# A change to a kernel

A Trainium2 kernel in Tile. Each change is traced through the code before it is run; then its result is given, and at the end why.

## The inputs

From the reference program:

~~~python
kernel_name = 'mk_macaron_d1_jaxref_r8_a7ddfe'
_drawn_inputs = setup_inputs
def setup_inputs(seed: int=0):
    np.random.seed(seed)
    _w = jnp.asarray
    def _L0_attn_setup():
        import jax, jax.numpy as jnp
        import numpy as np
        H = 32
        DN = 128
        DR = 64
        DV = 128
        DQ = DN + DR
        HID = 512
        NEG_INF = -1e+30
        key = jax.random.key(seed)
        k0, k1, k2, k3 = jax.random.split(key, 4)
        B, S = (4, 128)
        hidden_states = jax.random.normal(k0, (B, S, HID), dtype=jnp.float32)
        wq = jax.random.normal(k1, (HID, H * DQ), dtype=jnp.float32) * 0.02
        wkv = jax.random.normal(k2, (HID, H * (DN + DV) + DR), dtype=jnp.float32) * 0.02
        wo = jax.random.normal(k3, (H * DV, HID), dtype=jnp.float32) * 0.02
        return {'hidden_states': hidden_states, 'wq': wq, 'wkv': wkv, 'wo': wo}
    _L0_attn_in = _L0_attn_setup()
    def _L0_ffn_setup():
        import jax, jax.numpy as jnp
        import numpy as np
        BATCH, SEQ, D = (2, 256, 512)
        K, TOPK, RANK = (64, 16, 16)
        ALPHA = 32.0
        SCALING = ALPHA / RANK
        key = jax.random.key(seed)
        k1, k2, k3, k4 = jax.random.split(key, 4)
        x = jax.random.normal(k1, (BATCH, SEQ, D), dtype=jnp.float32)
        A = jax.random.normal(k2, (K, RANK, D), dtype=jnp.float32) * 0.02
        B = jax.random.normal(k3, (K, D, RANK), dtype=jnp.float32) * 0.02
        Wr = jax.random.normal(k4, (K, D), dtype=jnp.float32) * 0.02
        return {'x': x, 'A': A, 'B': B, 'Wr': Wr}
    _L0_ffn_in = _L0_ffn_setup()
    _d = {'L0_attn_hidden_states': _L0_attn_in['hidden_states'], 'L0_attn_wq': _L0_attn_in['wq'], 'L0_attn_wkv': _L0_attn_in['wkv'], 'L0_attn_wo': _L0_attn_in['wo'], 'L0_ffn_A': _L0_ffn_in['A'], 'L0_ffn_B': _L0_ffn_in['B'], 'L0_ffn_Wr': _L0_ffn_in['Wr']}
    _x0 = _d['L0_attn_hidden_states']
    _d['L0_attn_hidden_states'] = jax.random.normal(jax.random.fold_in(jax.random.key(seed), 1), (4, 256, 512), dtype=_x0.dtype)
    del _x0
    return _d
def setup_inputs(seed=0):
    import zlib
    import numpy as np
    out = dict(_drawn_inputs(seed))
    spreads = {}
    factors = {'L0_attn_wq': 4.189, 'L0_ffn_A': 2.73, 'L0_ffn_Wr': 2.896}
    for name, (base, spread) in spreads.items():
        noise = np.random.default_rng([zlib.crc32(name.encode()), seed]).standard_normal(out[name].shape)
        drawn = base * np.exp(spread * noise) if base else spread * noise
        out[name] = jnp.asarray(drawn.astype(out[name].dtype))
    for name, factor in factors.items():
        out[name] = (out[name] * factor).astype(out[name].dtype)
    return out
~~~

## The kernel

This version passes the check below.

~~~python
from contextlib import ExitStack
import concourse.bass as bass
import concourse.tile as tile
from concourse import mybir
from concourse._compat import with_exitstack
from concourse.masks import make_identity
F32 = mybir.dt.float32
AF = mybir.ActivationFunctionType
ALU = mybir.AluOpType
AX = mybir.AxisListType
P = 128
B, S, D = 4, 256, 512
N = B * S
NT = N // P
DC = D // P
H, DN, DR, DV = 32, 128, 64, 128
DQ = DN + DR
HG = 2
NG = H // HG
E, R = 64, 16
KR = E * R
KC = KR // P
SCALE = DQ ** -0.5
EPS = 1e-5
MASKED = -1e30
TAKEN = -3e38
@with_exitstack
def macaron_kernel(
    ctx: ExitStack,
    tc: tile.TileContext,
    x_in: bass.AP,
    wq: bass.AP,
    wkv: bass.AP,
    wo: bass.AP,
    a_t: bass.AP,
    b_t: bass.AP,
    wr_t: bass.AP,
    out: bass.AP,
):
    nc = tc.nc
    const = ctx.enter_context(tc.tile_pool(name="const", bufs=1))
    small = ctx.enter_context(tc.tile_pool(name="small", bufs=4))
    xscope = ctx.enter_context(ExitStack())
    xpool = xscope.enter_context(tc.tile_pool(name="xop", bufs=1))
    vpool = xscope.enter_context(tc.tile_pool(name="wv", bufs=1))
    ps_mm = ctx.enter_context(tc.tile_pool(name="ps_mm", bufs=5, space=bass.MemoryType.PSUM))
    ps_s = ctx.enter_context(tc.tile_pool(name="ps_s", bufs=1, space=bass.MemoryType.PSUM))
    ps_t = ctx.enter_context(tc.tile_pool(name="ps_t", bufs=2, space=bass.MemoryType.PSUM))
    x = const.tile([P, NT, D], F32, tag="x", name="x")
    def load_x(ts):
        for t in ts:
            nc.sync.dma_start(x[:, t, :], x_in[t * P : (t + 1) * P, :])
    load_x((0, 1))
    wr_sb = const.tile([P, DC, E], F32, tag="wr", name="wr_sb")
    nc.sync.dma_start(wr_sb, wr_t.rearrange("(c p) e -> p c e", p=P))
    ident = const.tile([P, P], F32, tag="ident", name="ident")
    make_identity(nc, ident)
    eps = const.tile([P, 1], F32, tag="eps", name="eps")
    nc.gpsimd.memset(eps, EPS)
    warm = const.tile([P, 1], F32, tag="warm", name="warm")
    nc.scalar.activation(warm, eps, AF.Sqrt)
    zeros = const.tile([P, P], F32, tag="zeros", name="zeros")
    nc.vector.memset(zeros, 0.0)
    idle = ps_s.tile([P, 512], F32, tag="s", name="idle")
    for _ in range(14):
        nc.tensor.matmul(idle[:, 0:P], lhsT=zeros, rhs=zeros, start=True, stop=True)
    mask = const.tile([P, 3, P], F32, tag="mask", name="mask")
    nc.gpsimd.memset(mask, 0.0)
    for blk in (0, 2):
        nc.gpsimd.affine_select(
            out=mask[:, blk, :],
            in_=mask[:, blk, :],
            compare_op=ALU.is_ge,
            fill=MASKED,
            base=0,
            pattern=[[-1, P]],
            channel_multiplier=1,
        )
    mask_f = mask.rearrange("p b k -> p (b k)")
    def norm_stats(ts, name):
        n = len(ts)
        mv = small.tile([P, n, 2], F32, tag="mv", name=f"mv_{name}")
        for j, t in enumerate(ts):
            st = small.tile([P, nc.vector.BN_STATS_DIM], F32, tag="st", name=f"st_{name}_{t}")
            tc.keep_in_program_order(nc.vector.bn_stats(out=st, in_=x[:, t, :]))
            nc.vector.bn_aggr(out=mv[:, j, :], in_=st)
        std = small.tile([P, n], F32, tag="std", name=f"std_{name}")
        nc.scalar.activation(std, mv[:, :, 1], AF.Sqrt, bias=eps)
        minus = small.tile([P, n], F32, tag="minus", name=f"minus_{name}")
        nc.scalar.mul(minus, mv[:, :, 0], -1.0)
        rstd = small.tile([P, n], F32, tag="rstd", name=f"rstd_{name}")
        nc.vector.reciprocal(rstd, std)
        bias = small.tile([P, n], F32, tag="bias", name=f"bias_{name}")
        for j in range(n):
            nc.scalar.mul(bias[:, j : j + 1], minus[:, j : j + 1], rstd[:, j : j + 1])
        return [(rstd[:, j : j + 1], bias[:, j : j + 1]) for j in range(n)]
    def normed(pool, ts, name):
        made = []
        for t, (rstd, bias) in zip(ts, norm_stats(ts, f"{name}_{ts[0]}")):
            xn = pool.tile([P, D], F32, tag="xn", name=f"xn_{name}_{t}")
            nc.scalar.activation(xn, x[:, t, :], AF.Identity, bias=bias, scale=rstd)
            made.append(xn)
        return made
    def transposed(xn, dst, name):
        pt = ps_t.tile([P, DC, P], F32, tag="pt", name=f"ptx_{name}")
        for c in range(DC):
            nc.tensor.transpose(pt[:, c, :], xn[:, c * P : (c + 1) * P], ident)
        nc.scalar.copy(dst, pt if dst.ndim == 3 else pt.rearrange("p (o c) k -> p o c k", o=2))
        return pt
    STEPS = (
        ("M1", 0, True, (0,)),
        ("M2", 2, True, (5,)),
        ("M6", 0, False, (2,)),
        ("M5", 1, True, (1,)),
        ("M7", 0, False, (4,)),
        ("M3", 1, False, (3,)),
        ("M4", 0, False, (6,)),
    )
    STEPS_LATE = (
        ("M1", 0, True, (0,)),
        ("M2", 2, True, (5,)),
        ("M3", 3, True, (2,)),
        ("M5", 1, True, (3, 7)),
        ("M6", 0, False, (3,)),
        ("M7", 0, False, (4,)),
        ("M4", 0, False, (6,)),
    )
    READS = (
        (0, 0, 0), (1, 1, 0), (0, 1, 0), (0, 1, 1), (1, 1, 1), (0, 0, 1), (1, 0, 0), (1, 1, 2)
    )
    LAST = (3, 4, 5, 6)
    def left_sums(eng, s, a11, a12, a21, a22, *of):
        s3 = s[3] if len(s) > 3 else a21
        r11, r12, r21, r22 = of or (a11, a12, a21, a22)
        eng.tensor_tensor(s[0], r21, r22, ALU.add)
        eng.tensor_tensor(s[1], s[0], r11, ALU.subtract)
        eng.tensor_tensor(s[2], r12, s[1], ALU.subtract)
        eng.tensor_tensor(s3, r11, r21, ALU.subtract)
        return {"M1": a11, "M2": a12, "M3": s[2], "M4": a22, "M5": s[0], "M6": s[1], "M7": s3}
    def right_sums(eng, t, b11, b12, b21, b22, late=None):
        late = late or eng
        eng.tensor_tensor(b12, b12, b11, ALU.subtract)
        eng.tensor_tensor(t[0], b22, b12, ALU.subtract)
        late.tensor_tensor(t[1], t[0], b11, ALU.subtract)
        late.tensor_tensor(t[2], b21, t[0], ALU.subtract)
        return {"M1": b11, "M2": b21, "M3": b22, "M4": t[2], "M5": b12, "M6": t[0], "M7": t[1]}
    def seven(product, read, name, steps=STEPS):
        banks = {}
        for m, b, first, reads in steps:
            if first:
                banks[b] = ps_mm.tile([P, 512], F32, tag="mm", name=f"{name}_{b}")
            product(m, banks[b], first)
            for r in reads:
                read(r, banks[b])
            yield
    def take(steps, n):
        for _ in range(n):
            next(steps, None)
    def load_experts(scope, name, side, eng, between=None):
        pool = scope.enter_context(
            tc.tile_pool(name=f"{name}_w", bufs=1, side=side, reuse_waits="tile")
        )
        b_sb = pool.tile([P, KC, D], F32, tag="b", name=f"b_{name}")
        bt = pool.tile([P, 3, 4, 256], F32, tag="bt", name=f"bt_{name}")
        a_sb = pool.tile([P, DC, KR], F32, tag="a", name=f"a_{name}")
        at = pool.tile([P, 3, 2, 512], F32, tag="at", name=f"at_{name}")
        a_v = a_t.rearrange("(c p) k -> p c k", p=P)
        b_v = b_t.rearrange("(c p) d -> p c d", p=P)
        def a_block(k, n):
            return slice(2 * k, 2 * k + 2), slice(512 * n, 512 * n + 512)
        def b_block(k, n):
            return slice(4 * k, 4 * k + 4), slice(256 * n, 256 * n + 256)
        for kn in ((0, 0), (1, 0), (1, 1), (0, 1)):
            c, e = a_block(*kn)
            nc.sync.dma_start(a_sb[:, c, e], a_v[:, c, e])
        if between is not None:
            between()
        for k in range(2):
            c = slice(4 * k, 4 * k + 4)
            nc.sync.dma_start(b_sb[:, c, :], b_v[:, c, :])
        every = [(k, n) for k in range(2) for n in range(2)]
        a_of = [a_sb[(slice(None), *a_block(*kn))] for kn in every]
        b_of = [b_sb[(slice(None), *b_block(*kn))] for kn in every]
        return (
            lambda: right_sums(eng, [at[:, i] for i in range(3)], *a_of, late=nc.gpsimd),
            lambda: right_sums(nc.gpsimd, [bt[:, i] for i in range(3)], *b_of),
        )
    def ffn(name, pairs, a_sums, b_sums, after, late):
        with ExitStack() as scope:
            work = scope.enter_context(
                tc.tile_pool(name=f"{name}_work", bufs=2, side="right", reuse_waits="tile")
            )
            def gates(n, ps):
                sc = work.tile([P, E], F32, tag="sc", name=f"sc_{n}")
                nc.vector.tensor_copy(sc, ps[:, 0:E])
                top = work.tile([P, 8], F32, tag="top", name=f"top_{n}")
                nc.vector.max(out=top, in_=sc)
                left = work.tile([P, E], F32, tag="left", name=f"left_{n}")
                nc.vector.match_replace(
                    out=left, in_to_replace=top, in_values=sc, imm_value=TAKEN
                )
                top2 = work.tile([P, 8], F32, tag="top2", name=f"top2_{n}")
                nc.vector.max(out=top2, in_=left)
                left2 = work.tile([P, E], F32, tag="left2", name=f"left2_{n}")
                nc.vector.match_replace(
                    out=left2, in_to_replace=top2, in_values=left, imm_value=TAKEN
                )
                nmax = work.tile([P, 1], F32, tag="nmax", name=f"nmax_{n}")
                nc.vector.tensor_scalar_mul(nmax, top[:, 0:1], -1.0)
                ex = ps[:, E : 2 * E]
                nc.scalar.activation(ex, sc, AF.Exp, bias=nmax)
                gate = work.tile([P, E], F32, tag="gate", name=f"gate_{n}", bufs=4)
                den = work.tile([P, 1], F32, tag="den", name=f"den_{n}")
                nc.vector.scalar_tensor_tensor(
                    gate, left2, TAKEN, ex, ALU.is_equal, ALU.mult, accum_out=den
                )
                rden = work.tile([P, 1], F32, tag="rden", name=f"rden_{n}")
                nc.vector.reciprocal(rden, den)
                nc.scalar.mul(gate, gate, rden)
                return gate
            def prepare(pair):
                n = f"{name}_{pair[0]}"
                tokens = normed(work, pair, name)
                yield
                xt = work.tile([P, 2, DC, P], F32, tag="fxT", name=f"fxT_{n}")
                pt = [transposed(tokens[i], xt[:, i], f"{name}_{t}") for i, t in enumerate(pair)]
                xs = work.tile([P, 4, 2, P], F32, tag="fxs", name=f"fxs_{n}")
                left = left_sums(
                    nc.vector,
                    [xs[:, i] for i in range(4)],
                    *(xt[:, i, k : k + 2] for i in range(2) for k in (0, 2)),
                    pt[0][:, 0:2],
                    pt[0][:, 2:4],
                    xt[:, 1, 0:2],
                    pt[1][:, 2:4],
                )
                lefts.append(left)
                yield
                gate = []
                for i, t in enumerate(pair):
                    ps = ps_mm.tile([P, 512], F32, tag="mm", name=f"pr_{name}_{t}")
                    for c in range(DC):
                        nc.tensor.matmul(
                            ps[:, :E],
                            lhsT=xt[:, i, c, :],
                            rhs=wr_sb[:, c, :],
                            start=(c == 0),
                            stop=(c == DC - 1),
                        )
                    gate.append(gates(f"{name}_{t}", ps))
                gated_by.append(gate)
            def hidden(pair, left, hgs):
                n = f"{name}_{pair[0]}"
                hg = hgs[pair] = work.tile([P, 2, KR], F32, tag="hg", name=f"hg_{n}")
                def product(m, ps, first):
                    for c in range(2):
                        nc.tensor.matmul(
                            ps,
                            lhsT=left[m][:, c, :],
                            rhs=a_right[m][:, c, :],
                            start=first and c == 0,
                            stop=c == 1,
                            skip_group_check=True,
                        )
                def read(r, ps):
                    i, j, adds = READS[r]
                    to = hg[:, i, j * 512 : (j + 1) * 512]
                    if adds == 1:
                        nc.vector.tensor_tensor(to, to, ps, ALU.add)
                    elif adds:
                        nc.vector.tensor_copy(to, ps)
                    else:
                        nc.scalar.copy(to, ps)
                steps = STEPS_LATE if late and pair == pairs[0] else STEPS
                yield from seven(product, read, f"ph_{n}", steps)
            def gated(hg, gate):
                ek = E // 2
                for j in range(2):
                    for i in range(2):
                        to = hg[:, i, j * 512 : (j + 1) * 512].rearrange("p (e r) -> p e r", r=R)
                        nc.gpsimd.tensor_tensor(
                            to,
                            to,
                            gate[i][:, j * ek : (j + 1) * ek].unsqueeze(2).to_broadcast([P, ek, R]),
                            ALU.mult,
                        )
            def turned(pair, hg):
                n = f"{name}_{pair[0]}"
                hgT = work.tile([P, 2, KC, P], F32, tag="hgT", name=f"hgT_{n}")
                hs = work.tile([P, 3, 4, P], F32, tag="hs", name=f"hs_{n}", bufs=1)
                s1, s2, s4 = (hs[:, i] for i in range(3))
                a11, a12, a21, a22 = (hgT[:, i, j : j + 4] for i in range(2) for j in (0, 4))
                for i, j in ((1, 0), (1, 1), (0, 0), (0, 1)):
                    pt = ps_t.tile([P, 4, P], F32, tag="pt", name=f"pth_{n}_{i}_{j}")
                    for c in range(4):
                        cc = j * 4 + c
                        nc.tensor.transpose(pt[:, c, :], hg[:, i, cc * P : (cc + 1) * P], ident)
                    nc.scalar.copy(hgT[:, i, j * 4 : j * 4 + 4, :], pt)
                    if (i, j) == (1, 1):
                        nc.vector.tensor_tensor(s1, a21, pt, ALU.add)
                    elif (i, j) == (0, 0):
                        nc.vector.tensor_tensor(s2, s1, pt, ALU.subtract)
                        nc.vector.tensor_tensor(a21, pt, a21, ALU.subtract)
                    elif (i, j) == (0, 1):
                        nc.vector.tensor_tensor(s4, pt, s2, ALU.subtract)
                return {
                    "M1": a11, "M2": a12, "M3": s4, "M4": a22, "M5": s1, "M6": s2, "M7": a21
                }
            def back(pair, left, b_right):
                n = f"{name}_{pair[0]}"
                def product(m, ps, first):
                    for c in range(4):
                        nc.tensor.matmul(
                            ps[:, 0:256],
                            lhsT=left[m][:, c, :],
                            rhs=b_right[m][:, c, :],
                            start=first and c == 0,
                            stop=c == 3,
                            skip_group_check=True,
                        )
                def read(r, ps):
                    i, j, _ = READS[r]
                    to = x[:, pair[i], j * 256 : (j + 1) * 256]
                    nc.vector.tensor_tensor(to, to, ps[:, 0:256], ALU.add)
                yield from seven(product, read, f"po_{n}")
            n = len(pairs)
            hgs, lefts, gated_by = {}, [], []
            tokens = prepare(pairs[0])
            take(tokens, 1)
            yield
            take(tokens, 2)
            a_right = a_sums()
            for u in range(n + 1):
                hid = hidden(pairs[u], lefts[u], hgs) if u < n else iter(())
                tokens = prepare(pairs[u + 1]) if u + 1 < n else iter(())
                take(hid, 1)
                take(tokens, 1)
                take(hid, 2)
                take(tokens, 1)
                take(hid, 1)
                take(tokens, 1)
                if 1 < u < n:
                    after(work, pairs[u - 2])
                if u > 0:
                    left = turned(pairs[u - 1], hgs[pairs[u - 1]])
                take(hid, 3)
                if u < n:
                    gated(hgs[pairs[u]], gated_by[u])
                if u == 0:
                    b_right = b_sums()
                if u > 0:
                    steps = back(pairs[u - 1], left, b_right)
                    take(steps, 4)
                    if u == n:
                        after(work, pairs[u - 2])
                    take(steps, 4)
            after(work, pairs[n - 1])
    wq_v = wq.rearrange("(c p) (h e) -> p c h e", p=P, e=DQ)
    wk_v = wkv[:, : H * DN].rearrange("(c p) (h e) -> p c h e", p=P, e=DN)
    wv_v = wkv[:, H * DN : H * (DN + DV)].rearrange("(c p) (h e) -> p c h e", p=P, e=DV)
    wo_v = wo.rearrange("(h p) d -> p h d", p=P)
    OUTER = {"M1": 0, "M2": 1, "M7": 2, "M4": 3, "M5": 4, "M6": 5, "M3": 6}
    INNER = {"M1": 0, "M2": 1, "M4": 3, "M5": 4, "M6": 5, "M3": 6, "M7": 7}
    xop = xpool.tile([P, 7, 8, S], F32, tag="xop", name="xop")
    def inner_sums(lo, hi):
        o = slice(lo, hi)
        left_sums(nc.vector, [xop[:, o, i] for i in range(4, 8)], *(xop[:, o, i] for i in range(4)))
    def norm_pair(work, pair):
        half, a = divmod(pair[0] // 2, 2)
        sl = slice(2 * a, 2 * a + 2)
        for i, xn in enumerate(normed(work, pair, "a")):
            dst = xop[:, 2 * half : 2 * half + 2, sl, i * P : (i + 1) * P]
            transposed(xn, dst, f"a_{pair[i]}")
        if half:
            left_sums(
                nc.vector, [xop[:, 4 + i, sl] for i in range(3)], *(xop[:, i, sl] for i in range(4))
            )
        elif a:
            inner_sums(0, 2)
    raw, rights, outs = {}, {}, {}
    def load(kind, p):
        if p >= NG:
            return
        pool = opool if kind == "o" else vpool
        w = pool.tile([P, HG, 512], F32, tag="w", name=f"w{kind}_{p}", bufs=2)
        if kind == "o":
            nc.sync.dma_start(w, wo_v[:, p * HG : (p + 1) * HG, :])
        else:
            for j in range(HG):
                nc.sync.dma_start(
                    w[:, j, :].rearrange("p (c e) -> p c e", c=DC), wv_v[:, :, p * HG + j]
                )
        raw[kind, p] = w
    def sums_of(kind, p):
        if p >= NG:
            return
        w = raw[kind, p]
        pool = opool if kind == "o" else vpool
        t = pool.tile([P, 3, 256], F32, tag="t", name=f"t{kind}_{p}", bufs=2 if kind == "o" else 1)
        if kind == "o":
            b = [w[:, k, n * 256 : (n + 1) * 256] for k in range(2) for n in range(2)]
        else:
            b = [w[:, n, k * 256 : (k + 1) * 256] for k in range(2) for n in range(2)]
        rights[kind, p] = right_sums(nc.gpsimd, [t[:, i, :] for i in range(3)], *b)
    def load_qk(p):
        if p >= NG:
            return
        w = {
            m: qkpool.tile([P, 7, P], F32, tag="w", name=f"wqk_{p}_{m}", bufs=8)
            for m in ("M1", "M5", "M2", "M6", "M7", "M3", "M4")
        }
        for m, k, n in (("M1", 0, 0), ("M5", 0, 1), ("M2", 1, 0), ("M3", 1, 1)):
            for i, view in enumerate((wq_v, wk_v)):
                nc.sync.dma_start(
                    w[m][:, i : i + 3 : 2], view[:, 2 * k : 2 * k + 2, p * HG + n, 0:DN]
                )
        right_sums(
            nc.gpsimd,
            [w[m][:, 0:4] for m in ("M6", "M7", "M4")],
            *(w[m][:, 0:4] for m in ("M1", "M5", "M2", "M3")),
        )
        rights["qk", p] = {
            m: right_sums(
                nc.gpsimd,
                [t[:, i] for i in range(4, 7)],
                *(t[:, i] for i in range(4)),
            )
            for m, t in w.items()
        }
    with ExitStack() as scope:
        experts = load_experts(
            scope, "f1", "right", nc.vector, lambda: load_x(range(2, NT))
        )
        load("v", 0)
        for _ in ffn(
            "f1", [(t, t + 1) for t in range(0, NT, 2)], *experts, after=norm_pair, late=True
        ):
            pass
    def right_pool(scope, name):
        return scope.enter_context(
            tc.tile_pool(name=name, bufs=2, side="right", reuse_waits="tile")
        )
    qkpool = right_pool(ctx, "wqk")
    hold = right_pool(ctx, "hold")
    opool = right_pool(ctx, "wo")
    attention = ExitStack()
    work = right_pool(attention, "work")
    pairs = right_pool(attention, "pairs")
    qks, vs, attns = {}, {}, {}
    BLOCK = ((0, 3), (1, 2))
    def chain(*parts):
        for part in parts:
            yield from part
    def make_qk(p):
        if p >= NG:
            return
        right = rights["qk", p]
        dst = qks[p] = pairs.tile([P, 4, 2, 512], F32, tag="qk", name=f"qk_{p}")
        def part(blocks, r):
            i, j, _ = READS[r]
            return dst[:, blocks, j, i * S : (i + 1) * S]
        def stage(ms, read, name):
            def product(n, ps, first):
                for i, m in enumerate(ms):
                    nc.tensor.matmul(
                        ps[:, i * S : (i + 1) * S],
                        lhsT=right[m][n],
                        rhs=xop[:, OUTER[m], INNER[n]],
                        start=first and i == 0,
                        stop=True,
                        skip_group_check=True,
                    )
            def read_all(r, ps):
                read(r, ps[:, 0 : len(ms) * S].rearrange("p (m s) -> p m s", s=S))
            yield from seven(product, read_all, f"pqk_{p}_{name}")
        def fresh(blocks):
            def read(r, ps):
                to = part(blocks, r)
                if READS[r][2]:
                    nc.vector.tensor_tensor(to, to, ps, ALU.add)
                else:
                    nc.scalar.copy(to, ps)
            return read
        def branch(blocks, into=None):
            def read(r, ps):
                to = part(blocks, r)
                of = to if READS[r][2] else part(slice(1, 2), r).to_broadcast(to.shape)
                nc.vector.tensor_tensor(to, of, ps, ALU.add)
                done(r, into)
            return read
        def onto(blocks, into=None):
            def read(r, ps):
                to = part(blocks, r)
                nc.vector.tensor_tensor(to, to, ps, ALU.add)
                done(r, into)
            return read
        def done(r, into):
            if into is not None and r in LAST:
                to, a, b = (part(slice(k, k + 1), r) for k in (into, 1, 2))
                nc.gpsimd.tensor_tensor(to, a, b, ALU.add)
        if p > 0:
            yield from stage(("M1", "M5"), fresh(slice(1, 3)), "a")
            yield from stage(("M2", "M6"), branch(slice(0, 2), 3), "b")
        else:
            nc.gpsimd.memset(dst[:, 2], 0.0)
            yield from stage(("M1",), fresh(slice(1, 2)), "m")
            yield from stage(("M2",), branch(slice(0, 1)), "n")
            yield from stage(("M6", "M5"), onto(slice(1, 3), 3), "a")
        yield from stage(("M7", "M3"), onto(slice(1, 4, 2), 2), "c")
        if p > 0:
            sums_of("v", p + 1)
        load_qk(p + 1)
        yield from stage(("M4",), onto(slice(1, 2)), "d")
    def make_v(p):
        if p >= NG:
            return
        right = rights["v", p]
        dst = vs[p] = pairs.tile([P, NT, HG, DV], F32, tag="v", name=f"v_{p}")
        def product(m, ps, first):
            for t in range(4):
                for c in range(2):
                    nc.tensor.matmul(
                        ps[:, t * P : (t + 1) * P],
                        lhsT=xop[:, OUTER[m], t // 2 * 2 + c, t % 2 * P : (t % 2 + 1) * P],
                        rhs=right[m][:, c * P : (c + 1) * P],
                        start=first and t == 0 and c == 0,
                        stop=c == 1,
                        skip_group_check=True,
                    )
        def read(r, ps):
            i, j, adds = READS[r]
            to = dst[:, i * 4 : (i + 1) * 4, j, :]
            of = ps.rearrange("p (t e) -> p t e", t=4)
            if adds:
                nc.vector.tensor_tensor(to, to, of, ALU.add)
            else:
                nc.scalar.copy(to, of)
        for i, _ in enumerate(seven(product, read, f"pv_{p}")):
            if i == 6 and p > 0:
                load("v", p + 1)
            yield
    def out_sums(p, engs):
        a = attns[p]
        s = hold.tile([P, 3, 512], F32, tag="so", name=f"so_{p}", bufs=1)
        n = 512 // len(engs)
        for k, eng in enumerate(engs):
            left_sums(
                eng,
                [s[:, i, k * n : (k + 1) * n] for i in range(3)],
                *(a[:, j, o + k * n : o + (k + 1) * n] for o in (0, 512) for j in range(2)),
            )
        outs[p] = {
            "M1": a[:, 0, 0:512],
            "M2": a[:, 1, 0:512],
            "M3": s[:, 2],
            "M4": a[:, 1, 512:1024],
            "M5": s[:, 0],
            "M6": s[:, 1],
            "M7": a[:, 0, 512:1024],
        }
    def project(p, u):
        right = rights["o", p]
        def product(m, ps, first):
            for tt in range(2):
                nc.tensor.matmul(
                    ps[:, tt * 256 : (tt + 1) * 256],
                    lhsT=outs[p][m][:, (2 * u + tt) * P : (2 * u + tt + 1) * P],
                    rhs=right[m],
                    start=first and tt == 0,
                    stop=True,
                    skip_group_check=True,
                )
        def read(r, ps):
            i, j, _ = READS[r]
            to = x[:, i * 4 + 2 * u : i * 4 + 2 * u + 2, j * 256 : (j + 1) * 256]
            nc.vector.tensor_tensor(to, to, ps.rearrange("p (t d) -> p t d", t=2), ALU.add)
        yield from seven(product, read, f"po_{p}_{u}")
    def probs(h, b):
        n = f"{h}_{b}"
        p, j = divmod(h, HG)
        half, a = divmod(b, 2)
        qT, kT = (qks[p][:, BLOCK[half][j], i, a * S : (a + 1) * S] for i in range(2))
        ps = ps_s.tile([P, 512], F32, tag="s", name=f"ps_{n}")
        nc.tensor.matmul(ps[:, 0:P], lhsT=qT[:, 0:P], rhs=kT[:, 0:P], start=True, stop=True)
        nc.tensor.matmul(ps[:, P : 3 * P], lhsT=qT[:, P : 2 * P], rhs=kT, start=True, stop=True)
        s = work.tile([P, 3 * P], F32, tag="s", name=f"s_{n}", bufs=3)
        least = small.tile([P, 2], F32, tag="least", name=f"least_{n}")
        den = small.tile([P, 2], F32, tag="aden", name=f"aden_{n}")
        rden = small.tile([P, 2], F32, tag="arden", name=f"arden_{n}")
        parts = (slice(0, P), slice(P, 3 * P))
        for i, cols in enumerate(parts):
            nc.vector.tensor_tensor_reduce(
                out=s[:, cols],
                in0=ps[:, cols],
                in1=mask_f[:, cols],
                scale=-SCALE,
                scalar=-TAKEN,
                op0=ALU.add,
                op1=ALU.min,
                accum_out=least[:, i : i + 1],
            )
        for i, cols in enumerate(parts):
            nc.scalar.activation(
                s[:, cols],
                s[:, cols],
                AF.Exp,
                bias=least[:, i : i + 1],
                scale=-1.0,
                accum_out=den[:, i : i + 1],
            )
        nc.vector.reciprocal(rden, den)
        for i, cols in enumerate(parts):
            nc.scalar.mul(s[:, cols], s[:, cols], rden[:, i : i + 1])
        return s
    def attend(h, b, pr):
        n = f"{h}_{b}"
        p, j = divmod(h, HG)
        if p not in attns:
            attns[p] = hold.tile([P, HG, N], F32, tag="attn", name=f"attn_{p}")
        pt = ps_t.tile([P, 4, P], F32, tag="pt", name=f"ptp_{n}")
        for blk in range(3):
            nc.tensor.transpose(pt[:, blk, :], pr[:, blk * P : (blk + 1) * P], ident)
        pT = work.tile([P, 3 * P], F32, tag="pT", name=f"pT_{n}")
        nc.scalar.copy(pT, pt[:, 0:3, :].rearrange("p b k -> p (b k)"))
        yield
        po = ps_t.tile([P, 512], F32, tag="pt", name=f"pa_{n}")
        nc.tensor.matmul(
            po[:, 0 : 2 * P],
            lhsT=vs[p][:, 2 * b, j, :],
            rhs=pT[:, 0 : 2 * P],
            start=True,
            stop=False,
        )
        nc.tensor.matmul(
            po[:, P : 2 * P],
            lhsT=vs[p][:, 2 * b + 1, j, :],
            rhs=pT[:, 2 * P : 3 * P],
            start=False,
            stop=True,
        )
        nc.scalar.copy(attns[p][:, j, b * S : (b + 1) * S], po[:, 0:S])
    sums_of("v", 0)
    load_qk(0)
    first_qk, first_v = make_qk(0), make_v(0)
    load("v", 1)
    take(first_v, 2)
    take(first_qk, 14)
    inner_sums(4, 6)
    take(first_v, 1)
    inner_sums(2, 4)
    inner_sums(6, 7)
    take(first_qk, 14)
    sums_of("v", 1)
    for k in (2, 2, 1, 1):
        take(first_qk, k)
        take(first_v, 1)
    take(first_qk, 12)
    UNITS = (
        "vvbvv",
        "vvbv",
        "qoqbqoq",
        "qoqbqoq",
        "qoqbqoq",
        "qoqbqoqoq",
        "qoqbqoqoq",
        "qoqqbqoqq",
    )
    LAST_UNITS = ("", "b", "oob", "oob", "oob", "oob", "ooob", "ooob")
    attending = []
    nothing = iter(())
    for p in range(NG):
        load("o", p)
        last = p == NG - 1
        streams = {"q": make_qk(p + 1), "v": make_v(p + 1), "o": nothing}
        for unit in range(HG * B):
            j, b = divmod(unit, B)
            h = p * HG + j
            streams["b"] = nothing
            if len(attending) > last:
                streams["b"] = attending.pop(0)
                take(streams["b"], 1)
            attending.append(attend(h, b, probs(h, b)))
            for k in (LAST_UNITS if last else UNITS)[unit]:
                take(streams[k], 1)
            if unit == last and p > 0:
                out_sums(p - 1, (nc.gpsimd,))
                streams["o"] = chain(*(project(p - 1, u) for u in range(2)))
            if unit == 0 and last:
                xscope.close()
                a_sums, b_sums = load_experts(ctx, "f2", "left", nc.gpsimd)
                a_right, b_right = a_sums(), b_sums()
                experts = (lambda: a_right), (lambda: b_right)
        for k in "qvo":
            take(streams[k], 100)
        sums_of("o", p)
    projecting = [project(NG - 1, u) for u in range(2)]
    outs[NG - 1] = {m: attns[NG - 1][:, j, 0:512] for j, m in enumerate(("M1", "M2"))}
    take(attending[0], 2)
    take(projecting[0], 2)
    take(attending[1], 2)
    take(projecting[1], 2)
    out_sums(NG - 1, (nc.vector, nc.gpsimd))
    attention.close()
    take(projecting[0], 7)
    def store(_, pair):
        for t in pair:
            for d in (slice(0, 256), slice(256, 512)):
                nc.sync.dma_start(out[t * P : (t + 1) * P, d], x[:, t, d])
    second_layer = ffn("f2", [(t, t + 4) for t in range(4)], *experts, after=store, late=False)
    next(second_layer)
    take(projecting[1], 7)
    for _ in second_layer:
        pass
def kernel(
    L0_attn_hidden_states,
    L0_attn_wq,
    L0_attn_wkv,
    L0_attn_wo,
    L0_ffn_A,
    L0_ffn_B,
    L0_ffn_Wr,
):
    import numpy as np
    import concourse.bacc as bacc
    from concourse.bass_utils import run_bass_kernel_spmd
    given = {
        "x": np.asarray(L0_attn_hidden_states).reshape(N, D),
        "wq": np.asarray(L0_attn_wq),
        "wkv": np.asarray(L0_attn_wkv),
        "wo": np.asarray(L0_attn_wo),
        "a_t": np.asarray(L0_ffn_A).reshape(KR, D).T,
        "b_t": np.asarray(L0_ffn_B).transpose(0, 2, 1).reshape(KR, D),
        "wr_t": np.asarray(L0_ffn_Wr).T,
    }
    nc = bacc.Bacc("TRN2", target_bir_lowering=False, num_devices=1)
    arrays, args = {}, []
    for name, a in given.items():
        a = np.ascontiguousarray(a)
        arrays[f"in_{name}"] = a
        args.append(
            nc.dram_tensor(f"in_{name}", a.shape, mybir.dt.from_np(a.dtype), kind="ExternalInput").ap()
        )
    args.append(nc.dram_tensor("out_x", (N, D), F32, kind="ExternalOutput").ap())
    with tile.TileContext(nc) as tc:
        macaron_kernel(tc, *args)
    r = run_bass_kernel_spmd(nc, [arrays], core_ids=[0])
    return r.results[0]["out_x"].reshape(B, S, D)
~~~

## The check

Each version is built for the chip and then run in the instruction-level simulator with its race detector on. The run must end, and the outputs must be finite and agree with the reference within bounds. A version can fail by a data race, a semaphore race, a deadlock, NaN or inf, wrong values, a read of memory that it has not written, or a refusal by the build. The simulator fills memory that was never written with NaN and refuses most reads of bytes that still belong to an earlier tile. Tile gives a tile its slot at its first write; tiles of one tag take their slots in the order in which the code first writes them, while other ready work may be reordered; a deadlock over slots is found when the kernel is built. The race detector takes semaphore waits and drains, with what follows from them, as order. Queue order serves between TensorE's matmuls and transposes, except in the row-tile case below; on another engine it does not order a compute instruction's write after an earlier compute instruction's read, whatever the distance. It also counts as data races, when nothing orders them, two engines on one PSUM bank and 32-partition quadrant, reads included; two matmuls from different row tiles of one tiling mode into one bank and quadrant; and two Pool instructions in which different Q7 cores both read or both write the same 16 partitions, the cores being counted from each operand's start partition. A wait on an engine's compute instruction covers its earlier compute instructions. Most reads of SBUF or PSUM bytes last written under another tensor's name are refused, padding included.

## Change 1, to the kernel above

~~~diff
--- before.py
+++ after.py
@@ -94,12 +94,10 @@
         for j in range(n):
             nc.scalar.mul(bias[:, j : j + 1], minus[:, j : j + 1], rstd[:, j : j + 1])
         return [(rstd[:, j : j + 1], bias[:, j : j + 1]) for j in range(n)]
-    def normed(pool, ts, name):
-        made = []
-        for t, (rstd, bias) in zip(ts, norm_stats(ts, f"{name}_{ts[0]}")):
-            xn = pool.tile([P, D], F32, tag="xn", name=f"xn_{name}_{t}")
+    def normed(pool, ts, name, made=None):
+        made = made or [pool.tile([P, D], F32, tag="xn", name=f"xn_{name}_{t}") for t in ts]
+        for t, xn, (rstd, bias) in zip(ts, made, norm_stats(ts, f"{name}_{ts[0]}")):
             nc.scalar.activation(xn, x[:, t, :], AF.Identity, bias=bias, scale=rstd)
-            made.append(xn)
         return made
     def transposed(xn, dst, name):
         pt = ps_t.tile([P, DC, P], F32, tag="pt", name=f"ptx_{name}")
@@ -333,14 +331,16 @@
             for u in range(n + 1):
                 hid = hidden(pairs[u], lefts[u], hgs) if u < n else iter(())
                 tokens = prepare(pairs[u + 1]) if u + 1 < n else iter(())
+                behind = after(work, pairs[u - 2]) if u > 1 else iter(())
                 take(hid, 1)
+                take(behind, 1)
                 take(tokens, 1)
                 take(hid, 2)
                 take(tokens, 1)
                 take(hid, 1)
                 take(tokens, 1)
-                if 1 < u < n:
-                    after(work, pairs[u - 2])
+                if u < n:
+                    take(behind, 1)
                 if u > 0:
                     left = turned(pairs[u - 1], hgs[pairs[u - 1]])
                 take(hid, 3)
@@ -350,11 +350,9 @@
                     b_right = b_sums()
                 if u > 0:
                     steps = back(pairs[u - 1], left, b_right)
-                    take(steps, 4)
-                    if u == n:
-                        after(work, pairs[u - 2])
-                    take(steps, 4)
-            after(work, pairs[n - 1])
+                    take(behind, 1)
+                    take(steps, 8)
+        yield from after(None, pairs[n - 1])
     wq_v = wq.rearrange("(c p) (h e) -> p c h e", p=P, e=DQ)
     wk_v = wkv[:, : H * DN].rearrange("(c p) (h e) -> p c h e", p=P, e=DN)
     wv_v = wkv[:, H * DN : H * (DN + DV)].rearrange("(c p) (h e) -> p c h e", p=P, e=DV)
@@ -368,7 +366,10 @@
     def norm_pair(work, pair):
         half, a = divmod(pair[0] // 2, 2)
         sl = slice(2 * a, 2 * a + 2)
-        for i, xn in enumerate(normed(work, pair, "a")):
+        where = [xop[:, 6, k : k + 2, :].rearrange("p a s -> p (a s)") for k in (4, 6)]
+        tokens = normed(work, pair, "a", where)
+        yield
+        for i, xn in enumerate(tokens):
             dst = xop[:, 2 * half : 2 * half + 2, sl, i * P : (i + 1) * P]
             transposed(xn, dst, f"a_{pair[i]}")
         if half:
@@ -432,10 +433,10 @@
             scope, "f1", "right", nc.vector, lambda: load_x(range(2, NT))
         )
         load("v", 0)
-        for _ in ffn(
+        first_layer = ffn(
             "f1", [(t, t + 1) for t in range(0, NT, 2)], *experts, after=norm_pair, late=True
-        ):
-            pass
+        )
+        take(first_layer, 2)
     def right_pool(scope, name):
         return scope.enter_context(
             tc.tile_pool(name=name, bufs=2, side="right", reuse_waits="tile")
@@ -645,6 +646,7 @@
     load("v", 1)
     take(first_v, 2)
     take(first_qk, 14)
+    take(first_layer, 1)
     inner_sums(4, 6)
     take(first_v, 1)
     inner_sums(2, 4)
@@ -703,6 +705,7 @@
     attention.close()
     take(projecting[0], 7)
     def store(_, pair):
+        yield
         for t in pair:
             for d in (slice(0, 256), slice(256, 512)):
                 nc.sync.dma_start(out[t * P : (t + 1) * P, d], x[:, t, d])
~~~

### Trace

1. The diff, hunk by hunk.
 - `normed` takes an optional `made`; the default still allocates tag `xn` tiles, now before `norm_stats`.
 - The `ffn` loop gets a generator `behind = after(work, pairs[u - 2])`, advanced after the first hidden step, again if `u < n`, and again before `back`.
 - `back` runs as `take(steps, 8)`. The last pair is handled by `yield from after(None, pairs[n - 1])`, outside the `with`.
 - `norm_pair` becomes a generator. It normalizes into `xop[:, 6, 4:6]` and `xop[:, 6, 6:8]`, yields, then transposes and sums.
 - The first layer is advanced twice inside its scope and once more after `take(first_qk, 14)`.
 - `store` yields before its DMAs.

2. `normed`: are the new destinations of legal shape? `xop` is [128, 7, 8, 256] F32. `xop[:, 6, k : k + 2, :]` is [128, 2, 256], two adjacent runs of 256, so `"p a s -> p (a s)"` gives a contiguous [128, 512], equal to `D`. `nc.scalar.activation` writes it in SBUF. The transposes read `xn[:, c * P : (c + 1) * P]` for c = 0..3, columns 0..511. `zip(ts, made, ...)` gives two tokens, two views and two statistics pairs. `made or [...]` tests a list, so it is well defined. In the default branch, `xn` tiles are still first written in the order of `ts`. The shapes close.

3. Is `xop[:, 6, 4:8]` free while it serves as scratch? The `xop` writers are:
 - The transposes write outer 0:2 or 2:4, inner 0..3.
 - The `left_sums` of a `half` pair writes outer 4, 5, 6 at `sl`, inner 0..3, and outer 2 in place.
 - `inner_sums(0, 2)` writes outer 0, 1, inner 4..7.
 - `inner_sums(6, 7)` writes outer 6, inner 4..7, and is called after the new `take(first_layer, 1)`.
 So no wanted value lies in the scratch when a norm overwrites it. The last scratch read is issued before `inner_sums(6, 7)` overwrites it. That pair is a PE read followed by a VectorE write on one tile, a WAR dependency that Tile's access history covers.

4. Is the scratch reused too early between pairs? At u=2 (n=4), `behind` is pair 0: the first take writes the scratch, the `u < n` take reads it by transposes, the third finds the generator exhausted. At u=3 pair 1 does the same. At u=4 pair 2 is normed by the first take, skips the middle one, and is transposed by the take before `back`. Then `after(None, pairs[3])` writes scratch once more. Each write follows the prior pair's reads in issue order, and the ScalarE write after PE reads receives a semaphore from Tile. All reads come after a write under the same tensor name, so no unwritten bytes and no foreign name appear.

5. Is x final when `behind` begins? At u=2, pair 0 received all seven `back` steps at u=1, since `take(steps, 8)` exhausts `seven`. At u=3, pair 1 received them at u=2. At u=4, pair 2 received them at u=3, and pair 3 gets them at u=4 before the final `after`. `bn_stats` and the activation therefore read completed rows. The earlier position of `behind` costs nothing in data.

6. Generator positions in the first layer. The first `next` ends at the bare `yield` after the first `take(tokens, 1)`. The second runs all five loop trips, leaves the `with`, and stops at `norm_pair`'s `yield` for pair (6, 7). The third, later, runs that pair's transposes and sums and ends; `next(steps, None)` absorbs the StopIteration. So each pair is handled exactly once.

7. Are closed pools used after their close? `f1_work` closes at the end of the `with` in `ffn`, before the second pause; `f1_w` closes when the outer scope ends, so the right-hand stack unwinds in order. The suspended `norm_pair` holds only `xop` views. `transposed` needs `ps_t`, `ident` and `xop`, whose pools are still open; `xscope.close()` comes only in the last group. The `small` tiles for rstd and bias are consumed inside `normed`, before the yield. Passing `None` is harmless because `norm_pair` only hands `work` to `normed`, which never touches its pool when `made` is given. Nothing dangles.

8. Do consumers now read `xop` before the deferred part writes it? The deferred pair has `half, a = 1, 1`, so it writes outer 2, 3, then 4, 5, 6 and outer 2 in place, at inner 2:4.
 - `take(first_v, 2)` runs M1 and M2: `OUTER` 0 and 1, inner 0..3.
 - `take(first_qk, 14)` for p=0 runs stage "m" (M1, seven steps) and stage "n" (M2, seven steps): outer 0 and 1, inner 0, 1 and 3..7.
 Outer 0 and 1 are complete since pair 1 called `inner_sums(0, 2)` at u=3. The fifteenth qk step, M6 with M5 at outer 5 and 4, comes after the deferred part, as does `first_v`'s M6 at outer 5.

9. Order of sums after the deferral: `inner_sums(4, 6)` reads outer 4, 5 inner 0..3, which pairs 2 and 3 have filled. `inner_sums(2, 4)` reads outer 2, 3, already including the in-place a11 − a21. `inner_sums(6, 7)` reads outer 6 inner 0..3. The deferred `left_sums` reads `xop[:, i, 2:4]` for i = 0..3; outer 0 and 1 there are never altered after pair 1, because their inner sums write only 4..7. The values match the former order.

10. Can slots deadlock? Tag `pt` has two slots. `prepare` uses two `ptx` tiles and their sums in one step, so `behind` cannot fall between them. The deferred transposes use `pt` while `first_v` keeps an `mm` bank open; the tags differ, and the transposes need nothing from that bank. Tags `st`, `mv` and `rstd` have four slots, each freed by work already issued. `keep_in_program_order` pins `bn_stats` of pair u−2 ahead of pair u+1; its inputs come from `back` in an earlier trip, so no backward edge forms. The `mm` sequence is unchanged. No cycle.

11. The second layer: `next(second_layer)` stops at the first yield, and the final `for` drives the rest. At u=2 and u=3 the second take issues the stores of pairs 0 and 1; at u=4 the take before `back` stores pair 2. The final `yield from` pauses once, and the loop resumes it to store pair 3. All eight tiles are stored, each after its last addition. The DMA source `x` stays in `const`.

12. PSUM: no new bank or accumulation group exists. The deferred transposes write whole `pt` tiles, read by ScalarE; the deferred pair's sums read SBUF. No SBUF allocation grows, since scratch lies within `xop`.

13. The riskiest new access is the last pair's scratch, held across fourteen qk steps; it closes because only `inner_sums(6, 7)`, issued after `take(first_layer, 1)`, overwrites it. The next is the late filling of outer 2..6, closed by `OUTER` being 0 and 1 for everything issued before. No fault was found, so the forecast is a pass.

Verdict before the run: it passes the check (chance of passing: 93 in 100).

### Result

The version passed the check.

## Why change 1 passed

A near version deadlocked:

~~~text
DeadlockException: Deadlock detected!
Tile wv_2_1441 (needed by I-1442, InstDMACopy from kernel.py::392) is waiting for a slot of tag 'w' of pool 'wv' (bufs=2); all of that tag's slots are held by wv_0_135, wv_1_1074.
Tile tv_1_1227 (needed by I-1229, InstTensorTensor from kernel.py::141) is waiting for a slot of tag 't' of pool 'wv' (bufs=1); all of that tag's slots are held by tv_0_1022.
Tile xn_f1_6_560 (needed by I-578, InstActivation from kernel.py::100) is waiting for a slot of tag 'xn' of pool 'f1_work' (bufs=2); all of that tag's slots are held by xn_a_0_540, xn_a_1_541.
[cut]
~~~

From that version to this one:

~~~diff
--- before.py
+++ after.py
@@ -367,7 +367,6 @@
         half, a = divmod(pair[0] // 2, 2)
         sl = slice(2 * a, 2 * a + 2)
-        last = pair[1] == NT - 1
         where = [xop[:, 6, k : k + 2, :].rearrange("p a s -> p (a s)") for k in (4, 6)]
-        tokens = normed(work, pair, "a", where if last else None)
+        tokens = normed(work, pair, "a", where)
         yield
         for i, xn in enumerate(tokens):
~~~

The change splits each `after` in two: `take(behind, 1)` normalizes the old pair, `take(tokens, 1)` follows, and the transposes come only at the second `take(behind, 1)`. Tag `xn` of `f1_work` has two slots.

At u=2 the near version, with `where if last else None`, puts pair 0 in `xn_a_0` and `xn_a_1`. `prepare` of the last pair then needs a slot for `xn_f1_6`. The message names exactly this wait and these two holders. They are freed only by the transposes of pair 0, which write `pt` tiles that the code first writes after those of `xn_f1_6`. Tiles of one tag are first written in code order, a rule from the stated Tile behaviour, so that wait closes a cycle. The message is cut and does not print this `pt` leg, so it is likely. The waits on `wv_2` and `tv_1` likely follow from it.

The version that passes hands every pair `where`: `tokens = normed(work, pair, "a", where)`. The paused tokens then hold no `xn` slot. The scratch, `xop[:, 6, 4:8]`, is wanted only from `inner_sums(6, 7)` on, issued after `take(first_layer, 1)`.

On a chip. No chip run of this version is shown, and a pass in the simulator leaves that open.

The trace in hindsight. The forecast was right, but the deciding risk was not tested. Step 10 asks whether slots can deadlock and covers `pt`, `mm`, `st`, `mv` and `rstd`; it leaves out `xn`, two slots, the tag the near version deadlocked on. Steps 3 and 4 establish that the scratch is free and is reused in order, without saying that it also keeps the paused tokens out of `xn`.

Step 3 is false in its list, "The `xop` writers are:". It omits `inner_sums(4, 6)` and `inner_sums(2, 4)`, which write outer 4, 5 and 2, 3 at inner 4..7; neither touches the scratch in outer 6, so its close stands.

The result settles the late filling of outer 2 to 6 and the pool closes for the simulator only.

To carry over. When a step that fills pooled tiles is split from the step that reads them, list every tag held across the gap and check whether work placed in the gap needs a slot of that tag before the readers can take their own slots.
